# A change to a kernel

A Trainium2 kernel in raw Bass. Each change is traced through the code before it is run; then its result is given, and at the end why.

## The inputs

From the reference program:

~~~python
kernel_name = 'mk_flamingo_gated_d2_seqx_r8_6b66bd'
~~~

The reference program's inputs, by name, type and shape:

~~~text
x: float32 [8, 56, 128]
ctx_1024: float32 [8, 1500, 128]
g_xattn: float32 [2]
g_ffn: float32 [2]
L0_xattn_Wq: float32 [128, 128]
L0_xattn_bq: float32 [128]
L0_xattn_Wk: float32 [128, 128]
L0_xattn_bk: float32 [128]
L0_xattn_Wv: float32 [128, 128]
L0_xattn_bv: float32 [128]
L0_xattn_Wo: float32 [128, 128]
L0_xattn_bo: float32 [128]
L0_ffn_gate_w: float32 [128, 8]
L0_ffn_gate_b: float32 [8]
L0_ffn_w1: float32 [8, 128, 512]
L0_ffn_b1: float32 [8, 512]
L0_ffn_w2: float32 [8, 512, 128]
L0_ffn_b2: float32 [8, 128]
L1_xattn_ln_g: float32 [128]
L1_xattn_ln_b: float32 [128]
L1_xattn_cln_g: float32 [128]
L1_xattn_cln_b: float32 [128]
L1_xattn_Wq: float32 [128, 1024]
L1_xattn_Wkv: float32 [128, 128]
L1_xattn_Wo: float32 [1024, 128]
L1_xattn_Wff1: float32 [128, 1024]
L1_xattn_Wff2: float32 [512, 128]
L1_ffn_w1: float32 [512, 128]
L1_ffn_conv_w: float32 [512, 1, 3]
L1_ffn_conv_b: float32 [512]
L1_ffn_w2: float32 [128, 512]
~~~

## The kernel

This version passes the check below. Parts that the changes do not touch are left out, as marked.

~~~python
import concourse.bass as bass
from concourse import mybir
from contextlib import ExitStack
import struct
B, S, D = 8, 56, 128
NK = 1500
H = 16
KT, NT = 125, 12
HS = H * S
HALF = HS // 2
RT = 2 * S
TOK = B * S
NTT = TOK // RT
CH, NCH = 500, 3
TPC = CH // KT
NH2 = 2 * NT
DK0, DK1 = 8, 64
NE, FF = 8, 512
FC = FF // 128
EPS = 1e-5
KHI_STACKED, KLO_STACKED = 8 * 16, 4 * 16
K0_BANK, K1_BANK, V0_BANK, K1_SECOND = (5, 6, 7), (2, 3, 4), (5, 6, 7), (7, 5, 1)
GATE_BANKS = ((2, 3), (4, 6))
MAX_ROWS_TILE = 7
SUMS_AT = (1, 2)
ADDED_BY_POOL = (4, 8)
LAG = 1
PREPARED = 5
TRIPLE, SINGLE = 3 * S, S
WORD_OF_ONES = struct.unpack("<f", b"\x80\x3f\x80\x3f")[0]
OUT_AT = (8, 10, 14)
RING_S, RING_P = 3, (6, 12)
FREE_ACC = 8
STATS_BY_EXPERT = (22, 10, 6, 10, 10, 10, 10)
CN_AT = (0, 0, 1, 1, 2, 2, 3, 3, 19, 21, 22, 23)
OUT_PARTS = 2
ROUND = 12582912.0
class Layer:
    def __init__(self, n, spare, group, banks, before, beside, first):
        self.n, self.spare, self.group = n, spare, group
        self.rows, self.tiles = 128, HS // 128
        self.nmax = self.tiles * NCH
        self.copies = 2 if n == 0 else 1
        self.split = (self.tiles + 1) // 2 * self.rows
        self.beside_banks = (7, FREE_ACC)
        self.before = self.scheduled(before, banks, 2)
        self.beside = [self.scheduled(beside, self.beside_banks, ahead) for ahead in range(3)]
        self.first = self.scheduled(first, self.beside_banks, 2)
    def scheduled(self, places, banks, most):
        schedule, held, last, turn = [[] for _ in range(NH2)], {}, None, 0
        for p, kind, c, ahead in sorted(places):
            if ahead > most:
                continue
            bank = None
            if kind in "TKV":
                bank, turn = banks[turn % len(banks)], turn + 1
            schedule[p].append((kind, c, ahead, bank, last if kind == "R" else held.get(bank)))
            if bank is not None:
                last = held[bank] = (kind, c, ahead)
        return schedule
    def max_chunk(self, c, b):
        return divmod(c, NCH) if self.n == 0 or (isinstance(b, int) and b == 0) else divmod(c, self.tiles)[::-1]
    def items(self, s):
        if isinstance(s, int) and s == 0:
            return self.first
        return self.beside[sum(exists(s, ahead) for ahead in (1, 2))]
def spread(kind, ahead, places, first=0):
    return [(p, kind, first + c, ahead) for c, p in enumerate(places)]
def evenly(lo, hi, n):
    return [lo + i * (hi - lo + 1) // n for i in range(n)]
def placed(*counts):
    return [p for p, n in enumerate(counts) for _ in range(n)]
# ... lines 73 to 85 left out
ALU = mybir.AluOpType
ACT = mybir.ActivationFunctionType
AX = mybir.AxisListType
def need(eng, sem, value):
    if isinstance(value, int) and value <= 0:
        return
    eng.wait_ge(sem, value)
def steps(eng, step):
    for s in range(2):
        step(s, s)
    with eng.Fori(1, B // 2 - 1) as pair:
        for par in range(2):
            step(2 * pair + par, par)
    for s in range(B - 2, B):
        step(s, s % 2)
def first_queries():
    for h in range(H):
        yield "Q", h
        for rt in range(L1.tiles):
            if min((128 * (rt + 1) - 1) // S + 1, H - 1) == h:
                for c in range(NCH):
                    yield "M", rt * NCH + c
    for c in range(FC):
        yield "F", c
def exists(s, ahead):
    return not isinstance(s, int) or s + ahead < B
def released(A, L, item, b):
    kind, c = item[0], item[1]
    return {"T": (A["tr_evac"], NCH * b + c + 1), "K": (A["klo_ready"], NCH * b + c + 1),
            "V": (A["v_ready"], L.copies * (NCH * b + c + 1)), "R": (A["max_in_q"], 2 * b + 1)}[kind]
def stacks(b, par, each):
    return each // 2 * (b - par) + each
def ctx_count(b, par):
    return 8 * (b - par) + 16
def build(nc, t, out):
    ctx = ExitStack()
    with ctx:
        ctx.enter_context(nc.allow_non_contiguous_dma(reason="biases, a few hundred values each"))
        def sb(name, shape, dt=fp32):
            return ctx.enter_context(nc.sbuf_tensor(name, shape, dt))
        def sem(name):
            return ctx.enter_context(nc.semaphore(name))
        bank = [ctx.enter_context(nc.psum_tensor(f"bank{i}", [128, 512], fp32)) for i in range(8)]
# ... lines 129 to 173 left out
        KS = sb("KS", [128, 2, 4, NK], bf16)
# ... lines 175 to 178 left out
        SP = partial[0:KT].rearrange("p (a n) -> p a n", a=2)
        khi = [halves[:].bitcast(bf16)[:, 0:NK], partial[:].bitcast(bf16)[:, 0:NK]]
        powers = sb("powers", [128, 2, NT])
        QS = sb("QS", [128, B, HS], bf16)
        QB = sb("QB", [128, B, HS], bf16)
        QM = QB
        P = sb("P", [KT, RING_P[0], HALF])
# ... lines 186 to 188 left out
        MB = sb("MB", [128, L0.tiles, 32], bf16)
# ... lines 190 to 201 left out
        def q0(g):
            return O2[:, 4, :].bitcast(bf16)[:, g % 2 * TOK:g % 2 * TOK + TOK]
        def stacked_queries(g, j):
            return QS[:].rearrange("p b (g j q) -> p b g j q", g=4, j=4)[:, :, g, j, :]
        def sT(c):
            return w1[:].rearrange("p e f -> p (e f)")[:, c * TOK:c * TOK + TOK]
        def side_bank(bk, kind, par):
            if bk != FREE_ACC:
                return bank[bk]
            return acc_bank[par if kind == "V" else 1 - par]
        def main_keys(b):
            return KS[:, b % 3 % 2, b % 3 // 2 * 2, :]
        def low_keys(b):
            return KS[:, b % 3 % 2, b % 3 // 2 * 2 + 1, :]
        def probabilities(L, k):
            k = k % RING_P[L.n]
            if k < RING_P[0]:
                return P[:, k, :]
            return w2[0:KT].rearrange("p e c d -> p (e c d)")[:, (k - RING_P[0]) * HALF:(k - RING_P[0] + 1) * HALF]
        def stats_context(b):
            if b < 4:
                return ctxN[:, b % 2]
            free = QS[0:KT].rearrange("p b n -> p (b n)").bitcast(fp32)
            return free[:, b % 2 * NT * 128:(b % 2 + 1) * NT * 128].rearrange("p (t d) -> p t d", d=128)
# ... lines 226 to 233 left out
        E = {k: sem(k) for k in """
# ... lines 235 to 243 left out
        def attention_sems(n):
            names = ("stats_v", "rstd", "shift", "cn_ready", "tr_done", "tr_evac",
                     "kproj", "khi_ready", "klo_ready", "vproj", "v_ready", "max_scores", "max_taken",
                     "max_final", "max_block", "max_row", "max_in_q", "scores", "exps", "pv",
                     "sum0", "sum1", "sums_mm", "sum_shuffled", "sum_rec", "normed", "stats_in0", "stats_in1",
                     "khi_copied0", "khi_copied1", "khi_copied2")
            return {k: sem(f"{k}_{n}") for k in names} \
                | {f"ctx_in{par}": sem(f"ctx_in{par}_{n}") for par in range(2)} \
                | ({f"{k}{par}": sem(f"{k}{par}") for k in ("khi_stacked", "klo_stacked") for par in range(2)} if n == 0 else {})
        A0, A1 = attention_sems(0), attention_sems(1)
        block = ctx.enter_context(nc.Block())
        ctx_h = t["ctx_1024"].rearrange("b (p t) d -> b p t d", t=NT)
        NCONST, NW, NMOE, NX, NBC = [0], [0], [0], [0], [0]
        counts = {"k_in": 0, "w_in": 0, "moe_in": 0, "x_in": 0, "v_in": 0}
        def add_tile(unit, eng, A, b, half, t_):
            need(eng, A["exps"], NH2 * b + 2 * t_ + half + 1)
            if t_ == 1:
                need(eng, A["sums_mm"], b)
            else:
                need(eng, A[f"sum{half}"], (NT - 1) * b + t_ - 1)
            a = probabilities(L1, 2 * t_ + half)
            other = probabilities(L1, half) if t_ == 1 else SP[:, half, :]
            unit.tensor_tensor(SP[:, half, :], a, other, ALU.add).then_inc(A[f"sum{half}"], 1)
        h2 = O2[0:RT, 0:5, :].rearrange("p a n -> p (a n)")[:, 0:NTT * FF].rearrange("p (i f) -> p i f", i=NTT)
        q2 = QS[0:RT, 0:3, :].rearrange("p a n -> p (a n)")[:, 0:NTT * FF].rearrange("p (i f) -> p i f", i=NTT)
        def hqT(c):
            return QB[:, 0:2, :].rearrange("p a n -> p (a n)")[:, c * TOK:c * TOK + TOK]
        def hq_bank(c):
            return bank[(0, 1, 6, 7)[c]][:].bitcast(bf16)[:, 0:TOK]
        @block.sync
        def _(sp):
            def load(dst, src, s, key):
                sp.dma_start(dst, src).then_inc(s, 16)
                counts[key] += 16
# ... lines 278 to 285 left out
            def fetch(b):
                sp.dma_start(xT[:, b % 2], t["ctxT"][b]).then_inc(A0[f"ctx_in{b % 2}"], 16)
# ... lines 288 to 297 left out
            def stack(b):
                par = b % 2
                need(sp, A0["klo_ready"], NCH * (b + 1))
                need(sp, A0["scores"], NH2 * (b - 1))
                for g in range(4):
                    sp.dma_start(KS[64:96, par, g, :], klo[32 * g:32 * g + 32, :]).then_inc(A0[f"klo_stacked{par}"], 16)
                for g in range(4):
                    for r in range(2):
                        sp.dma_start(KS[32 * r:32 * r + 32, par, g, :], khi[par][32 * g:32 * g + 32, :])\
                            .then_inc(A0[f"khi_stacked{par}"], 16)
# ... lines 308 to 357 left out
            def fetch1(b):
                need(sp, A1["cn_ready"], NT * (b - 1))
                sp.dma_start(ctxN[:, b % 2], ctx_h[b]).then_inc(A1[f"ctx_in{b % 2}"], 16)
            def fetch_stats(b):
                need(sp, A1["stats_v"], 8 * (b - 2) + 1 if b >= 6 else 0)
                sp.dma_start(stats_context(b), ctx_h[b]).then_inc(A1[f"stats_in{b % 2}"], 16)
            def copy_khi(b):
                sp.wait_ge(A1["khi_ready"], NCH * (b + 1))
                sp.dma_start(low_keys(b)[0:64], main_keys(b)[0:64]).then_inc(A1[f"khi_copied{b % 3}"], 16)
# ... lines 367 to 382 left out
        BC_IN = 16 * (2 * 2 + 2 + 7 + 4)
        filled = {}
        @block.gpsimd
        def _(pool):
            def put(name, dst, value):
                nc.gpsimd.memset(dst, value).then_inc(fill, 1)
                filled[name] = max(filled.values(), default=0) + 1
                pool.wait_ge(fill, filled[name])
            put("wq0", wq0[:, :, 3, :], 0.0)
            put("bq0", bq0[96:128, :], 0.0)
            put("half", powers[:, 0], -0.5)
            put("three_halves", powers[:, 1], 1.5)
            def estimate_rstd(var, r, tmp, n, width, done):
                p = slice(0, n)
                def step(ins):
                    ins.then_inc(done[0], 1)
                    done[1] += 1
                    need(pool, done[0], done[1])
                step(nc.gpsimd.tensor_tensor(r, var, powers[p, 0, 0:width], ALU.pow))
                step(nc.gpsimd.tensor_tensor(tmp, var, r, ALU.mult))
                step(nc.gpsimd.tensor_tensor(tmp, tmp, r, ALU.mult))
                step(nc.gpsimd.tensor_tensor(tmp, tmp, powers[p, 0, 0:width], ALU.mult))
                step(nc.gpsimd.tensor_tensor(tmp, tmp, powers[p, 1, 0:width], ALU.add))
                return nc.gpsimd.tensor_tensor(r, r, tmp, ALU.mult)
            token_steps = [E["rstd_step"], 0]
            def token_rstd(k):
                row = [sm1[0:RT, i, :] for i in range(5)]
                pool.wait_ge(E["var_ready"], k + 1)
                estimate_rstd(row[2], row[4], row[3], RT, NTT, token_steps).then_inc(E["rstd_ready"], 1)
                pool.wait_ge(E["rstd_ready"], k + 1)
            def context_rstd(b, par):
                r = [*(st_work[0:KT, par, k, :] for k in range(4)), *(stb[0:KT, b, k, :] for k in range(2))]
                need(pool, A1["stats_v"], 8 * (b + 1))
                estimate_rstd(r[2], r[5], r[3], KT, NT, [A1["rstd"], 6 * b]).then_inc(A1["rstd"], 1)
                need(pool, A1["rstd"], 6 * (b + 1))
                nc.gpsimd.tensor_tensor(r[4], r[0], r[5], ALU.mult).then_inc(A1["shift"], 1)
                need(pool, A1["shift"], b + 1)
            def sum_tiles(s, first, end):
                for t_ in range(first, end):
                    add_tile(nc.gpsimd, pool, A1, s, 0, t_)
                    if t_ in ADDED_BY_POOL:
                        add_tile(nc.gpsimd, pool, A1, s, 1, t_)
                need(pool, A1["sum0"], (NT - 1) * s + end - 1)
            def max_rows(A, b):
                pool.wait_ge(A["max_final"], b + 1)
                need(pool, A["max_row"], 2 * b)
                nc.gpsimd.tensor_tensor(MB[:], mx[:][..., None].broadcast_to([128, L0.tiles, 32]),
                                        mmask1[:][:, None, :].broadcast_to([128, L0.tiles, 32]), ALU.mult)\
                    .then_inc(A["max_block"], 1)
            token_rstd(0)
            pool.wait_ge(A0["max_scores"], 1)
            put("KS0", KS[96:128].rearrange("p a g n -> p (a g n)").bitcast(fp32), WORD_OF_ONES)
            put("VS0", values_[:].rearrange("p (m n) -> p m n", n=40)[:, :, 24:32], 1.0)
            put("ones", ones[:], 1.0)
            pool.wait_ge(v_in, counts["v_in"])
            for b in range(B):
                max_rows(A0, b)
            context_rstd(0, 0)
            context_rstd(1, 1)
            token_rstd(1)
            pool.wait_ge(E["z_ready"], 2)
            for b in range(3):
                put("KS1", low_keys(b)[64:128].bitcast(fp32), WORD_OF_ONES)
            context_rstd(2, 0)
            pool.wait_ge(E["expert_added"], 1)
            put("QB1", QB[96:128].rearrange("p b n -> p (b n)").bitcast(fp32), 0.0)
            for b in range(3, B):
                context_rstd(b, b % 2)
            token_rstd(2)
# ... lines 452 to 459 left out
        def _(v):
            count = {}
            def signal(ins, key="vector_chain"):
                count[key] = count.get(key, 0) + 1
                ins.then_inc(E[key], 1)
            def link(ins, key="vector_chain"):
                signal(ins, key)
                v.wait_ge(E[key], count[key])
# ... lines 468 to 487 left out
            def item(A, L, kind, c, bk, b, par):
                cols = slice(c * CH, c * CH + CH)
                if kind == "K":
                    need(v, A["khi_ready"], NCH * b + c + 1)
                    if L.n == 0:
                        need(v, A[f"klo_stacked{1 - par}"], stacks(b - 1, 1 - par, KLO_STACKED))
                        nc.vector.scalar_tensor_tensor(klo[:, cols], side_bank(bk, kind, par)[:, 0:CH], bk0[:, 0:1], khi[par][:, cols],
                                                       ALU.add, ALU.subtract).then_inc(A["klo_ready"], 1)
                    else:
                        low = main_keys(b)[64:128, cols]
                        nc.vector.tensor_tensor(low, side_bank(bk, kind, par)[64:128, 0:CH], low, ALU.subtract).then_inc(A["klo_ready"], 1)
                elif kind == "M":
                    need(v, A["max_scores"], L.nmax * b + c + 1)
                    rt, j = L.max_chunk(c, b)
                    if c == 0:
                        need(v, A["max_final"], b)
                    nc.vector.tensor_reduce(mxc[:, rt * NCH + j:rt * NCH + j + 1], bank[(c + par) % 2][:, 0:CH], AX.X, ALU.max)\
                        .then_inc(A["max_taken"], 1)
                    if c == L.nmax - 1:
                        need(v, A["max_taken"], L.nmax * (b + 1))
                        need(v, A["max_block"], b)
                        nc.vector.tensor_reduce(mx[0:L.rows, 0:L.tiles],
                                                mxc[0:L.rows, 0:L.nmax].rearrange("p (r c) -> p r c", c=NCH), AX.X, ALU.max)\
                            .then_inc(A["max_final"], 1)
            def normalise0(b, par):
                A, acc = A0, acc_bank[par]
                need(v, A["pv"], NT * (b + 1))
                need(v, A["normed"], b)
                for lo, hi, row in ((0, TRIPLE, 24), (TRIPLE, TRIPLE + SINGLE, 16)):
                    nc.vector.stream_shuffle(rsum[:, lo:hi], acc[:, lo:hi], [row] * 32).then_inc(A["sum_shuffled"], 1)
                need(v, A["sum_shuffled"], 2 * (b + 1))
                nc.vector.reciprocal(rsum[:, 0:224], rsum[:, 0:224]).then_inc(A["sum_rec"], 1)
                need(v, A["sum_rec"], b + 1)
                nc.vector.tensor_tensor(O2[:, 0:4, bass.ds(b * S, S)], acc[:, 0:224].rearrange("p (a q) -> p a q", q=S),
                                        rsum[:, 0:224].rearrange("p (a q) -> p a q", q=S), ALU.mult).then_inc(A["normed"], 1)
            def normalise(A, L, b, par, parts=1):
                n_ = HS * L.group // 128 // parts
                need(v, A["sums_mm"], b + 1)
                for part in range(parts):
                    cols = slice(part * n_, part * n_ + n_)
                    nc.vector.reciprocal(rsum[:, cols], bank[7][:, cols]).then_inc(A["sum_rec"], 1)
                    need(v, A["sum_rec"], b + 1 + part)
                    if part == 0:
                        need(v, A["pv"], NT * (b + 1))
                    nc.vector.tensor_tensor(O2[:, part * n_ // S:(part + 1) * n_ // S, bass.ds(b * S, S)],
                                            acc_bank[par][:, cols].rearrange("p (a q) -> p a q", q=S),
                                            rsum[:, cols].rearrange("p (a q) -> p a q", q=S), ALU.mult)\
                        .then_inc(A["normed"], 1)
            def stats1(b, k):
                A = A1
                if k < NT:
                    if k == 0:
                        if b < 4:
                            v.wait_ge(A[f"ctx_in{b % 2}"], ctx_count(b, b % 2))
                        else:
                            v.wait_ge(A[f"stats_in{b % 2}"], 16 * (b // 2 - 1))
                    ins = nc.vector.bn_stats(st6[0:KT, k, :], stats_context(b)[:, k, :])
                    if k == NT - 1:
                        ins.then_inc(A["stats_v"], 1)
                    return
                need(v, A["stats_v"], 8 * b + 1)
                need(v, A["shift"], b - 1)
                f = [st6[0:KT, :, k] for k in range(6)]
                r = [st_work[0:KT, b % 2, k, :] for k in range(4)]
                steps = [0]
                def step(ins):
                    steps[0] += 1
                    ins.then_inc(A["stats_v"], 1)
                    need(v, A["stats_v"], 8 * b + 1 + steps[0])
                step(nc.vector.tensor_tensor(r[1], f[1], f[4], ALU.subtract))
                step(nc.vector.tensor_tensor(r[0], f[1], f[4], ALU.add))
                step(nc.vector.tensor_scalar(r[0], r[0], -0.5, None, ALU.mult))
                step(nc.vector.tensor_tensor(r[1], r[1], r[1], ALU.mult))
                step(nc.vector.tensor_tensor(r[2], f[2], f[5], ALU.add))
                step(nc.vector.tensor_scalar(r[2], r[2], 1.0 / D, EPS, ALU.mult, ALU.add))
                step(nc.vector.scalar_tensor_tensor(r[2], r[1], 0.25, r[2], ALU.mult, ALU.add))
                assert steps[0] == 7
            def output_weights():
                v.wait_ge(moe_in, counts["moe_in"])
                nc.vector.tensor_scalar(bvb, ones[:, 0:RT], bv0[:, 0:1], None, ALU.mult).then_inc(E["wo0_ready"], 1)
                for j in range(4):
                    nc.vector.tensor_scalar(wo0[:, j, :], woT[:], qmask[:, j:j + 1], None, ALU.mult).then_inc(E["wo0_ready"], 1)
            def step(A, L, s, par):
                for p in range(NH2):
                    if p == SUMS_AT[L.n] and not (isinstance(s, int) and s == 0):
                        if L.n == 0:
                            normalise0(s - 1, 1 - par)
                        else:
                            normalise(A, L, s - 1, 1 - par)
                        if L.n == 0 and isinstance(s, int) and s == B - 1:
                            output_weights()
                    if L.n == 1 and p == 1 and s > 0:
                        add_tile(nc.vector, v, A, s - 1, 1, NT - 1)
                    for kind, c, ahead, bk, _ in L.items(s)[p]:
                        item(A, L, kind, c, bk, s + ahead, (par + ahead) % 2)
                    if L.n == 0 and isinstance(s, int) and s == B - 1:
                        parts = [(b, k) for b in range(2) for k in range(NT + 1)]
                        for b, k in parts[p * len(parts) // NH2:(p + 1) * len(parts) // NH2]:
                            stats1(b, k)
                    t_, odd = divmod(p - 3, 2)
                    if L.n == 1 and odd == 0 and t_ >= 1 and t_ not in ADDED_BY_POOL:
                        add_tile(nc.vector, v, A, s, 1, t_)
            def prepare(A, L, places):
                for items in places:
                    for kind, c, b, bk, _ in items:
                        item(A, L, kind, c, bk, b, b)
            v.wait_ge(w_in, counts["w_in"])
            for g in range(4):
                v.wait_ge(E["q0_hi"], g + 1)
                link(nc.vector.scalar_tensor_tensor(q0(g)[32:64, :], q0_bank[g][32:64, 0:TOK], bq0[32:64, g:g + 1],
                                                    q0(g)[32:64, :], ALU.add, ALU.subtract), "q0_lo")
                for j in (1, 2, 3):
                    last = nc.vector.tensor_scalar(stacked_queries(g, j), q0(g).rearrange("p (b q) -> p b q", b=B),
                                                   qmask[:, j:j + 1], None, ALU.mult)
                signal(last, "q0_stacked")
            for c in range(NCH):
                item(A0, L0, "K", c, K0_BANK[c], 0, 0)
            for c in range(L0.nmax):
                item(A0, L0, "M", c, None, 0, 0)
            for c in range(NCH):
                item(A0, L0, "K", c, K1_BANK[c], 1, 1)
            for s in range(B):
                step(A0, L0, s, s % 2)
            normalise0(B - 1, 1)
            v.wait_ge(E["tanh_ready"], 1)
            v.wait_ge(E["wo0_done"], 1)
            ob = moe[:]
            link(nc.vector.tensor_tensor(ob, bank[0][0:RT, :].rearrange("p (i d) -> p i d", i=NTT),
# ... lines 616 to 621 left out
            def col(k):
                return sm1[0:RT, 8 + k, :]
            def bc(a):
                return a[:, :, None].broadcast_to([RT, NTT, NE])
# ... lines 626 to 633 left out
            def first_best(s, o):
                link(nc.vector.tensor_reduce(col(3), s, AX.X, ALU.max))
                link(nc.vector.tensor_tensor(t_, s, bc(col(3)), ALU.is_equal))
                link(nc.vector.tensor_tensor(t_, t_, iota8[:], ALU.mult))
                link(nc.vector.tensor_reduce(col(4), t_, AX.X, ALU.max))
                link(nc.vector.tensor_tensor(o, iota8[:], bc(col(4)), ALU.is_equal))
# ... lines 640 to 647 left out
            def add_expert(e):
                v.wait_ge(E["expert_out"], e + 1)
                for i in range(NTT):
                    y = bank[6][0:RT, i * 128:i * 128 + 128]
                    if e == 0:
                        last = nc.vector.tensor_scalar(moe[:, i, :], y, m_[:, i, e:e + 1], None, ALU.mult)
                    else:
                        last = nc.vector.scalar_tensor_tensor(moe[:, i, :], y, m_[:, i, e:e + 1], moe[:, i, :],
                                                              ALU.mult, ALU.add)
                link(last, "expert_added")
            def weigh(e):
                if e >= 2:
                    v.wait_ge(E["xw_tr"], e - 1)
                signal(nc.vector.tensor_tensor(xw[:, e % 2], z[:], w_[:, :, e:e + 1].broadcast_to([RT, NTT, 128]), ALU.mult),
                       "xw_ready")
            def weight_means():
                v.wait_ge(bc_in, BC_IN)
                for k, w in enumerate((bw1[:], bw2[:].rearrange("p c d -> p (c d)"))):
                    signal(nc.vector.tensor_reduce(wqs[:, k:k + 1], w, AX.X, ALU.add, apply_absolute_value=True), "wabs_ready")
            def ternary():
                v.wait_ge(E["wmean_done"], 1)
                link(nc.vector.tensor_scalar(wqs[:, 2:4], bank[7][:, 0:2], 1.0 / (D * FF), EPS, ALU.mult, ALU.max), "wmean_read")
                link(nc.vector.reciprocal(wqs[:, 4:6], wqs[:, 2:4]))
                for k, w in enumerate((bw1[:], bw2[:].rearrange("p c d -> p (c d)"))):
                    link(nc.vector.tensor_scalar(w, w, wqs[:, 4 + k:5 + k], ROUND, ALU.mult, ALU.add))
                    link(nc.vector.tensor_scalar(w, w, ROUND, 1.0, ALU.subtract, ALU.min))
                    if k == 0:
                        link(nc.vector.tensor_scalar(w, w, -1.0, wqs[:, 2:3], ALU.max, ALU.mult))
                    else:
                        link(nc.vector.tensor_scalar(bw2t[:].rearrange("p c d -> p (c d)"), w, -1.0, None, ALU.max))
# ... lines 678 to 698 left out
            for i in range(NTT):
                last = nc.vector.scalar_tensor_tensor(x[:, i, :], bank[6][0:RT, i * 128:i * 128 + 128], col(6)[:, i:i + 1],
                                                      x[:, i, :], ALU.mult, ALU.add)
            link(last, "expert_added")
            layernorm(x, z, 2, twice=True)
            for c in range(NCH):
                item(A1, L1, "K", c, K1_SECOND[c], 1, 1)
            def query(h):
                v.wait_ge(E["q1_hi"], h + 1)
                q = slice(h * S, h * S + S)
                signal(nc.vector.tensor_tensor(QB[0:64, :, q], q1_bank[h % 3][0:64, 0:TOK].rearrange("p (b q) -> p b q", b=B),
                                               QS[0:64, :, q], ALU.subtract), "q1_lo")
            def gate(c):
                v.wait_ge(E["ff_tanh"], c + 1)
                e1, hb, gb = O2[:, c, :], *(bank[i][:, 0:TOK] for i in GATE_BANKS[c % 2])
                link(nc.vector.scalar_tensor_tensor(e1, e1, 1.0, gb, ALU.add, ALU.mult))
                link(nc.vector.scalar_tensor_tensor(sT(c), e1, 0.5, hb, ALU.mult, ALU.mult), "ff_silu")
            for kind, c in first_queries():
                if kind == "Q":
                    query(c)
                elif kind == "M":
                    item(A1, L1, "M", c, None, 0, 0)
                else:
                    gate(c)
            for s in range(B):
                step(A1, L1, s, s % 2)
            add_tile(nc.vector, v, A1, B - 1, 1, NT - 1)
            normalise(A1, L1, B - 1, 1, OUT_PARTS)
            v.wait_ge(E["out1_done"], 1)
            link(nc.vector.scalar_tensor_tensor(x[:], bank[0][0:RT, :].rearrange("p (i d) -> p i d", i=NTT), tgates[0:RT, 1:2],
                                                x[:], ALU.mult, ALU.add))
            layernorm(x, z, 3)
            def row_scale(inv):
                link(nc.vector.tensor_scalar(inv, inv, EPS, 1.0 / 127.0, ALU.max, ALU.mult))
                link(nc.vector.reciprocal(sm1[0:RT, 20, :], inv))
                return sm1[0:RT, 20, :]
            inv = sm1[0:RT, 21, :]
            link(nc.vector.tensor_reduce(inv, z[:], AX.X, ALU.max, apply_absolute_value=True))
            sc = row_scale(inv)
            for i in range(NTT):
                last = nc.vector.tensor_scalar(z[:, i], z[:, i], sc[:, i:i + 1], ROUND, ALU.mult, ALU.add)
            link(last)
            link(nc.vector.tensor_scalar(z[:], z[:], ROUND, 127.0, ALU.subtract, ALU.min))
            for i in range(NTT):
                last = nc.vector.tensor_scalar(moe[:, i], z[:, i], -128.0, inv[:, i:i + 1], ALU.max, ALU.mult)
            link(last, "xq_ready")
            for c in range(FC + 1):
                if c < FC:
                    v.wait_ge(E["conv_centre"], c + 1)
                    hb, d = (a.rearrange("p (b q) -> p b q", b=B) for a in (bank[2 + c][:, 0:TOK], uT[:, 0, c, :]))
                    signal(nc.vector.scalar_tensor_tensor(d[:, :, 1:S], hb[:, :, 0:S - 1], convw[:, c, 0:1], d[:, :, 1:S],
                                                          ALU.mult, ALU.add), "conv_left")
                if c > 0:
# ... lines 752 to 786 left out
        def _(a):
            def done(ins, key):
                ins.then_inc(E[key], 1)
            def item(A, L, kind, c, bk, b, par):
                cols = slice(c * CH, c * CH + CH)
                if kind == "T":
                    need(a, A["tr_done"], NCH * b + c + 1)
                    nc.scalar.activation(xT[:, par, cols], side_bank(bk, kind, par)[:, 0:CH], ACT.Identity, bias=lng[:, 3:4],
                                         scale=lng[:, 2:3]).then_inc(A["tr_evac"], 1)
                elif kind == "K":
                    need(a, A["kproj"], NCH * b + c + 1)
                    if L.n == 0:
                        if c == 0:
                            need(a, A["max_scores"], L.nmax * (b - 1))
                            need(a, A[f"khi_stacked{par}"], stacks(b - 2, par, KHI_STACKED))
                        ins = nc.scalar.activation(khi[par][:, cols], side_bank(bk, kind, par)[:, 0:CH], ACT.Identity, bias=bk0[:, 0:1])
                    else:
                        ins = nc.scalar.copy(main_keys(b)[:, cols], side_bank(bk, kind, par)[:, 0:CH])
                    ins.then_inc(A["khi_ready"], 1)
                elif kind == "V":
                    need(a, A["vproj"], NCH * b + c + 1)
                    if L.n == 0:
                        src = side_bank(bk, kind, par)[0:KT, :].rearrange("p (m n) -> p m n", n=64)
                        dst = VS0[:, par, c * TPC:c * TPC + TPC].rearrange("p t (h k) n -> p (t h) k n", h=2)
                        nc.scalar.copy(dst[:, :, :, 0:24], src[:, :, 0:48].rearrange("p m (k n) -> p m k n", k=2))\
                            .then_inc(A["v_ready"], 1)
                        nc.scalar.copy(dst[:, :, :, 32:40], src[:, :, 48:64].rearrange("p m (k n) -> p m k n", k=2))\
                            .then_inc(A["v_ready"], 1)
                    else:
                        nc.scalar.copy(VS1[:, par, c * TPC:c * TPC + TPC, 0:DK1],
                                       side_bank(bk, kind, par)[0:KT, :].rearrange("p (t n) -> p t n", t=TPC)[:, :, DK1:128])\
                            .then_inc(A["v_ready"], 1)
                elif kind in "RS":
                    half = "RS".index(kind)
                    lo, hi = ((0, L.split), (L.split, HS))[half]
                    need(a, A["max_row"], 2 * b + half + 1)
                    nc.scalar.copy((QS, QB)[L.n][L.spare:L.spare + 32, bass.ds(b, 1), lo:hi].rearrange("p o n -> p (o n)"),
                                   (bank[7], acc_bank[par])[half][L.spare:L.spare + 32, 0:hi - lo])\
                        .then_inc(A["max_in_q"], 1)
            def normalise(b, tiles):
                a.wait_ge(A1["shift"], b + 1)
                need(a, A1[f"ctx_in{b % 2}"], ctx_count(b, b % 2))
                need(a, A1["tr_done"], NCH * (b - 1))
                for t_ in tiles:
                    nc.scalar.activation(cn[b % 2][:, t_, :], ctxN[:, b % 2, t_, :], ACT.Identity,
                                         bias=stb[0:KT, b, 0, t_:t_ + 1], scale=stb[0:KT, b, 1, t_:t_ + 1])\
                        .then_inc(A1["cn_ready"], 1)
            def step(A, L, scale, s, par):
                for k in range(NH2):
                    need(a, A["scores"], NH2 * s + k + 1)
                    old = k // 2 - RING_P[L.n] // 2
                    need(a, A["pv"], NT * s + old + 1)
                    if L.n == 1:
                        need(a, A[f"sum{k % 2}"], (NT - 1) * s + (max(old, 1) if old >= 0 else old + 1))
                    nc.scalar.activation(probabilities(L, k), score_bank[k % RING_S][0:KT, 0:HALF], ACT.Exp, scale=scale)\
                        .then_inc(A["exps"], 1)
                    if k >= 1:
                        for kind, c, ahead, bk, _ in L.items(s)[k - 1]:
                            item(A, L, kind, c, bk, s + ahead, (par + ahead) % 2)
                    if L.n == 0 and isinstance(s, int) and s == B - 1 and k >= NH2 - NT // 2:
                        first = 2 * (k - NH2 + NT // 2)
                        normalise(0, (first, first + 1))
                    if L.n == 1 and exists(s, 3) and k in CN_AT:
                        normalise(s + 3, [t_ for t_, at in enumerate(CN_AT) if at == k])
            def prepare(A, L, places):
                for items in places:
                    for kind, c, b, bk, _ in items:
                        item(A, L, kind, c, bk, b, b)
# ... lines 855 to 858 left out
            def mask(g):
                a.wait_ge(E["q0_lo"], g + 1)
                done(nc.scalar.activation(stacked_queries(g, 0), q0(g).rearrange("p (b q) -> p b q", b=B), ACT.Identity,
                                          scale=qmask[:, 0:1]), "q0_masked")
# ... lines 863 to 891 left out
            def weighed(e):
                a.wait_ge(E["xw_tr"], e + 1)
                if e >= 2:
                    a.wait_ge(E["up_done"], FC * (e - 2) + FC)
                done(nc.scalar.copy(xwT[:, e % 2, :], bank[e % 2][:, 0:TOK]), "xwT_ready")
            weighed(0)
            for e in range(NE):
                for c in range(FC):
                    if c == 0 and e >= 2:
                        a.wait_ge(E["expert_out"], e - 1)
                    a.wait_ge(E["up_done"], FC * e + c + 1)
# ... lines 903 to 916 left out
            def query(h):
                a.wait_ge(E["q1_proj"], h + 1)
                done(nc.scalar.copy(QS[:, :, h * S:h * S + S], q1_bank[h % 3][:, 0:TOK].rearrange("p (b q) -> p b q", b=B)),
                     "q1_hi")
            def gate(c):
                a.wait_ge(E["ff_proj"], c + 1)
                done(nc.scalar.activation(O2[:, c, :], bank[GATE_BANKS[c % 2][1]][:, 0:TOK], ACT.Tanh, scale=0.5), "ff_tanh")
# ... lines 924 to 949 left out
        def _(pe):
            def done(ins, key):
                ins.then_inc(E[key], 1)
            def tokens_transposed(src, dst):
                for i in range(NTT):
                    last = nc.tensor.transpose(dst[:, i * RT:i * RT + RT], src[:, i, :], ident[0:RT, 0:RT])
                return last
            def item(A, L, kind, c, bk, after, b, par):
                if after is not None:
                    need(pe, *released(A, L, after, after[2]))
                elif bk == FREE_ACC:
                    need(pe, A["normed"], b - (1 if kind == "V" else 2))
                elif kind in "TKV" and L.n == 1:
                    need(pe, A["sum_rec"], b - (1 if kind == "V" else 2))
                if kind == "T":
                    if c == 0:
                        need(pe, A["cn_ready"], NT * (b + 1))
                    for k in range(TPC):
                        last = nc.tensor.transpose(side_bank(bk, kind, par)[:, k * KT:k * KT + KT], cn[par][:, c * TPC + k, :],
                                                   ident[0:KT, 0:KT])
                    last.then_inc(A["tr_done"], 1)
                elif kind == "K":
                    if L.n == 1:
                        need(pe, A["tr_evac"], NCH * b + c + 1)
                    elif c == 0:
                        need(pe, A[f"ctx_in{par}"], ctx_count(b, par))
                    nc.tensor.matmul(side_bank(bk, kind, par)[:, 0:CH], wkT[:] if L.n == 0 else wk1[:].rearrange("p a n -> p (a n)"),
                                     xT[:, par, c * CH:c * CH + CH], start=True, stop=True).then_inc(A["kproj"], 1)
                elif kind == "V":
                    if L.n == 1:
                        need(pe, A["klo_ready"], NCH * b + c + 1)
                    for k in range(TPC):
                        kk = (c * TPC + k) * KT
                        last = nc.tensor.matmul(side_bank(bk, kind, par)[0:KT, k * 128:k * 128 + 128], xT[:, par, kk:kk + KT],
                                                wvT[:] if L.n == 0 else wv1[:], start=True, stop=True)
                    last.then_inc(A["vproj"], 1)
                elif kind == "M":
                    rt, j = L.max_chunk(c, b)
                    need(pe, A["max_taken"], L.nmax * b + c - 1)
                    if L.n == 1 and rt == 0:
                        need(pe, A["klo_ready"], NCH * b + j + 1)
                    if L.n == 0 and rt == 0:
                        need(pe, A["khi_ready"], NCH * b + j + 1)
                    rows, keys = slice(rt * L.rows, rt * L.rows + L.rows), slice(j * CH, j * CH + CH)
                    nc.tensor.matmul(bank[(c + par) % 2][:, 0:CH],
                                     (QM if L.n == 0 else QS)[:, bass.ds(b, 1), rows].rearrange("p o n -> p (o n)"),
                                     khi[par][:, keys] if L.n == 0 else main_keys(b)[:, keys],
                                     start=True, stop=True).then_inc(A["max_scores"], 1)
                elif kind == "R":
                    need(pe, A["max_block"], b + 1)
                    need(pe, A["normed"], b - 1)
                    for rt in range(L.tiles):
                        half, col = divmod(rt * L.rows, L.split)
                        last = nc.tensor.matmul((bank[7], acc_bank[par])[half][L.spare:L.spare + 32, col:col + L.rows],
                                                MB[0:L.rows, rt, :], identb[0:L.rows, 0:L.rows], start=True, stop=True,
                                                tile_position=(0, L.spare))
                        if col + L.rows == L.split or rt == L.tiles - 1:
                            last.then_inc(A["max_row"], 1)
            def scores(A, L, b, par, k):
                t_, half = divmod(k, 2)
                need(pe, A["exps"], NH2 * b + k + 1 - RING_S)
                if k == 0:
# ... lines 1012 to 1019 left out
                if L.n == 0:
                    for j in range(2):
                        g = 2 * half + j
                        last = nc.tensor.matmul(dst[0:KT, j * 224:j * 224 + 224], KS[:, par, g, keys],
                                                QS[:, bass.ds(b, 1), g * 224:g * 224 + 224].rearrange("p o n -> p (o n)"),
                                                start=True, stop=True)
                else:
                    cols = slice(half * HALF, half * HALF + HALF)
                    nc.tensor.matmul(dst[0:KT, 0:HALF], main_keys(b)[:, keys],
                                     QS[:, bass.ds(b, 1), cols].rearrange("p o n -> p (o n)"), start=True, stop=False)
# ... lines 1030 to 1032 left out
            def values(A, L, b, par, t_):
                need(pe, A["exps"], NH2 * b + 2 * t_ + 2)
                if t_ == 0:
                    need(pe, A["v_ready"], L.copies * NCH * (b + 1))
                    need(pe, A["normed"], b - 1)
                if L.n == 0:
                    for lo, n_, first in ((0, TRIPLE, 0), (TRIPLE, SINGLE, 8)):
                        for g in range(4):
                            half, k = divmod(g, 2)
                            col = k * TRIPLE if lo == 0 else 2 * TRIPLE + k * SINGLE
                            last = nc.tensor.matmul(acc_bank[par][32 * g:32 * g + 32, lo:lo + n_],
                                                    VS0[:, par, t_, g, first:first + 32],
                                                    probabilities(L, 2 * t_ + half)[:, col:col + n_],
                                                    start=(t_ == 0 and lo == 0), stop=(t_ == NT - 1),
                                                    tile_position=(0, 32 * g), skip_group_check=True)
                    last.then_inc(A["pv"], 1)
                    return
                n_ = HS * L.group // 128
                for g in range(128 // L.group):
                    half, col = divmod(g * n_, HALF)
                    rows = slice(L.group * g, L.group * g + L.group)
                    p = probabilities(L, 2 * t_ + half)[:, col:col + n_]
                    last = nc.tensor.matmul(acc_bank[par][rows, 0:n_], VS1[:, par, t_, 0:DK1], p,
                                            start=(t_ == 0), stop=(t_ == NT - 1), tile_position=(0, L.group * g),
                                            skip_group_check=True)
                last.then_inc(A["pv"], 1)
            def sums(b, par):
                A = A1
                for half in range(2):
                    need(pe, A[f"sum{half}"], (NT - 1) * (b + 1))
                for g in range(2):
                    last = nc.tensor.matmul(bank[7][64 * g:64 * g + 64, 0:HALF], ones[0:KT, 0:64], SP[:, g, :],
                                            start=True, stop=True, tile_position=(0, 64 * g), skip_group_check=True)
                last.then_inc(A["sums_mm"], 1)
            def attend(A, L, s, par, output):
                if isinstance(s, int) and s == 0:
                    scores(A, L, s, par, 0)
                    scores(A, L, s, par, 1)
                for p in range(NH2):
                    if L.n == 1 and p == SUMS_AT[1] and s > 0:
                        sums(s - 1, 1 - par)
                    if p + 2 < NH2:
                        scores(A, L, s, par, p + 2)
                    elif exists(s, 1):
                        scores(A, L, s + 1, 1 - par, p + 2 - NH2)
                    for kind, c, ahead, bk, after in L.items(s)[p]:
                        if after is not None:
                            after = (*after[0:2], s + after[2])
                        item(A, L, kind, c, bk, after, s + ahead, (par + ahead) % 2)
                    if L.n == 0:
                        t_, odd = divmod(p - 1 - LAG, 2)
                        if odd == 0 and t_ >= 0:
                            values(A, L, s, par, t_)
                        elif odd == 0 and not (isinstance(s, int) and s == 0):
                            values(A, L, s - 1, 1 - par, NT + t_)
                    elif p % 4 == 1:
                        for t_ in ((p - 5) // 2, (p - 5) // 2 + 1):
                            if t_ >= 0:
                                values(A, L, s, par, t_)
                            elif s > 0:
                                values(A, L, s - 1, 1 - par, NT + t_)
                    if isinstance(s, int) and s == B - 1 and p in OUT_AT:
                        output(OUT_AT.index(p))
                if not exists(s, 1):
                    for t_ in (range((NH2 - 2 - LAG) // 2 + 1, NT) if L.n == 0 else range(NT - 2, NT)):
                        values(A, L, s, par, t_)
            def prepare(A, L, places):
                for items in places:
                    for kind, c, b, bk, after in items:
                        item(A, L, kind, c, bk, after, b, b)
# ... lines 1103 to 1132 left out
            def output0(i):
                pe.wait_ge(E["wo0_ready"], 5)
                nc.tensor.matmul(bank[0][0:RT, i * 128:i * 128 + 128], bvb, woT[:], start=(i == 0), stop=False,
                                 skip_group_check=True)
                pe.wait_ge(A0["normed"], 2 * i + 2)
                for j in range(4):
                    last = nc.tensor.matmul(bank[0][0:RT, i * 128:i * 128 + 128], O2[:, j, i * RT:i * RT + RT], wo0[:, j, :],
                                            start=False, stop=(j == 3), skip_group_check=True)
                if i == NTT - 1:
                    done(last, "wo0_done")
# ... lines 1143 to 1154 left out
            def down(e):
                if e >= 1:
                    pe.wait_ge(E["expert_added"], e)
                pe.wait_ge(E["hidden_ready"], FC * e + FC)
                for i in range(NTT):
                    for c in range(FC):
                        last = nc.tensor.matmul(bank[6][0:RT, i * 128:i * 128 + 128], hT[:, e % 2, c, i * RT:i * RT + RT],
                                                w2[:, e, c, :], start=(i == 0 and c == 0), stop=(c == FC - 1),
                                                skip_group_check=True)
                done(last, "expert_out")
            prepare(A1, L1, L1.before[3:PREPARED])
            need(pe, A1["v_ready"], NCH)
            def weighed(e):
                pe.wait_ge(E["xw_ready"], e + 1)
                if e >= 2:
                    pe.wait_ge(E["xwT_ready"], e - 1)
                done(tokens_transposed(xw[:, e % 2], bank[e % 2]), "xw_tr")
# ... lines 1172 to 1204 left out
            def query(h):
                if h >= 3:
                    pe.wait_ge(E["q1_lo"], h - 2)
                done(nc.tensor.matmul(q1_bank[h % 3][:, 0:TOK], wq1[:, h].rearrange("p a n -> p (a n)"), zT[:],
                                      start=True, stop=True), "q1_proj")
            def gate(c):
                pe.wait_ge(E["q1_lo"], H)
                if c >= 2:
                    pe.wait_ge(E["ff_silu"], c - 1)
                nc.tensor.matmul(bank[GATE_BANKS[c % 2][0]][:, 0:TOK], wff1[:, c, :], zT[:], start=True, stop=True)
                done(nc.tensor.matmul(bank[GATE_BANKS[c % 2][1]][:, 0:TOK], wff1[:, FC + c, :], zT[:], start=True, stop=True), "ff_proj")
# ... lines 1216 to 1230 left out
            def output1(i):
                for k in (*range(H // 2, H // 2 + FC), *range(H // 2)):
                    if k == 0:
                        pe.wait_ge(A1["normed"], 2 * i + 2)
                    elif i == NTT - 1 and k < H // 2 and k % (H // 2 // OUT_PARTS) == 0:
                        pe.wait_ge(A1["normed"], 2 * i + 2 + k // (H // 2 // OUT_PARTS))
                    lhsT = O2[:, k, i * RT:i * RT + RT] if k < H // 2 else sT(k - H // 2)[:, i * RT:i * RT + RT]
                    rhs = wo1[:, k, :] if k < H // 2 else wff2[:, k - H // 2, :]
                    last = nc.tensor.matmul(bank[0][0:RT, i * 128:i * 128 + 128], lhsT, rhs, start=(i == 0 and k == H // 2),
                                            stop=(k == H // 2 - 1), skip_group_check=True)
                if i == NTT - 1:
                    done(last, "out1_done")
# ... lines 1243 to 1265 left out
            for c in range(FC):
                pe.wait_ge(E[("hqT_even", "hqT_odd")[c % 2]], c // 2 + 1)
                for i in range(NTT):
                    last = nc.tensor.matmul(bank[2][0:RT, i * 128:i * 128 + 128], hqT(c)[:, i * RT:i * RT + RT],
                                            bw2t[:, c, :], start=(i == 0 and c == 0), stop=(c == FC - 1), skip_group_check=True)
            done(last, "lin2_done")
def kernel(**inputs):
# ... lines 1273 to 1285 left out
    arrays["c_mmask1"] = -np.tile(np.arange(32) == 0, (128, 1)).astype(np.float32)
    arrays["c_iota8"] = np.tile(np.arange(NE, 0, -1, dtype=np.float32), (RT, NTT, 1))
    arrays["c_iota1"] = np.tile(np.arange(1, NE + 1, dtype=np.float32), (RT, NTT, 1))
    nc = bacc.Bacc("TRN2", target_bir_lowering=False, num_devices=1)
    t = {k: nc.dram_tensor(f"in_{k}", a.shape, mybir.dt.from_np(a.dtype), kind="ExternalInput").ap()
         for k, a in arrays.items()}
    out = nc.dram_tensor("out", (B, S, D), fp32, kind="ExternalOutput").ap()
# ... lines 1293 to 1296 left out
~~~

## The check

Each version is built for the chip and then run in the instruction-level simulator with its race detector on. The run must end, and the outputs must be finite and agree with the reference within bounds. A version can fail by a data race, a semaphore race, a deadlock, NaN or inf, wrong values, a read of memory that it has not written, or a refusal by the build. The simulator fills memory that was never written with NaN and refuses most reads of bytes that still belong to an earlier tile. The race detector takes semaphore waits and drains, with what follows from them, as order. Queue order serves between TensorE's matmuls and transposes, except in the row-tile case below; on another engine it does not order a compute instruction's write after an earlier compute instruction's read, whatever the distance. It also counts as data races, when nothing orders them, two engines on one PSUM bank and 32-partition quadrant, reads included; two matmuls from different row tiles of one tiling mode into one bank and quadrant; and two Pool instructions in which different Q7 cores both read or both write the same 16 partitions, the cores being counted from each operand's start partition. A wait on an engine's compute instruction covers its earlier compute instructions. Most reads of SBUF or PSUM bytes last written under another tensor's name are refused, padding included.

## Change 1, to the kernel above

~~~diff
--- before.py
+++ after.py
@@ -23,7 +23,6 @@
 GATE_BANKS = ((2, 3), (4, 6))
 MAX_ROWS_TILE = 7
 SUMS_AT = (1, 2)
-ADDED_BY_POOL = (4, 8)
 LAG = 1
 PREPARED = 5
 TRIPLE, SINGLE = 3 * S, S
@@ -420,9 +419,9 @@
             def sum_tiles(s, first, end):
                 for t_ in range(first, end):
                     add_tile(nc.gpsimd, pool, A1, s, 0, t_)
-                    if t_ in ADDED_BY_POOL:
-                        add_tile(nc.gpsimd, pool, A1, s, 1, t_)
-                need(pool, A1["sum0"], (NT - 1) * s + end - 1)
+                    add_tile(nc.gpsimd, pool, A1, s, 1, t_)
+                for half in range(2):
+                    need(pool, A1[f"sum{half}"], (NT - 1) * s + end - 1)
             def max_rows(A, b):
                 pool.wait_ge(A["max_final"], b + 1)
                 need(pool, A["max_row"], 2 * b)
@@ -523,6 +522,7 @@
             def normalise(A, L, b, par, parts=1):
                 n_ = HS * L.group // 128 // parts
                 need(v, A["sums_mm"], b + 1)
+                need(v, A["normed"], b)
                 for part in range(parts):
                     cols = slice(part * n_, part * n_ + n_)
                     nc.vector.reciprocal(rsum[:, cols], bank[7][:, cols]).then_inc(A["sum_rec"], 1)
@@ -576,17 +576,12 @@
                             normalise(A, L, s - 1, 1 - par)
                         if L.n == 0 and isinstance(s, int) and s == B - 1:
                             output_weights()
-                    if L.n == 1 and p == 1 and s > 0:
-                        add_tile(nc.vector, v, A, s - 1, 1, NT - 1)
                     for kind, c, ahead, bk, _ in L.items(s)[p]:
                         item(A, L, kind, c, bk, s + ahead, (par + ahead) % 2)
                     if L.n == 0 and isinstance(s, int) and s == B - 1:
                         parts = [(b, k) for b in range(2) for k in range(NT + 1)]
                         for b, k in parts[p * len(parts) // NH2:(p + 1) * len(parts) // NH2]:
                             stats1(b, k)
-                    t_, odd = divmod(p - 3, 2)
-                    if L.n == 1 and odd == 0 and t_ >= 1 and t_ not in ADDED_BY_POOL:
-                        add_tile(nc.vector, v, A, s, 1, t_)
             def prepare(A, L, places):
                 for items in places:
                     for kind, c, b, bk, _ in items:
@@ -722,7 +717,6 @@
                     gate(c)
             for s in range(B):
                 step(A1, L1, s, s % 2)
-            add_tile(nc.vector, v, A1, B - 1, 1, NT - 1)
             normalise(A1, L1, B - 1, 1, OUT_PARTS)
             v.wait_ge(E["out1_done"], 1)
             link(nc.vector.scalar_tensor_tensor(x[:], bank[0][0:RT, :].rearrange("p (i d) -> p i d", i=NTT), tgates[0:RT, 1:2],
@@ -1060,6 +1054,7 @@
                 A = A1
                 for half in range(2):
                     need(pe, A[f"sum{half}"], (NT - 1) * (b + 1))
+                need(pe, A["sum_rec"], b)
                 for g in range(2):
                     last = nc.tensor.matmul(bank[7][64 * g:64 * g + 64, 0:HALF], ones[0:KT, 0:64], SP[:, g, :],
                                             start=True, stop=True, tile_position=(0, 64 * g), skip_group_check=True)
~~~

### Trace

1. The hunks, in order.
 - Hunk 1 deletes `ADDED_BY_POOL`.
 - Hunk 2, `sum_tiles`: Pool issues both halves for every `t_`, then waits on `sum0` and `sum1`. It touches `SP`, `P`, the `w2` ring slots and `exps`.
 - Hunk 3, `normalise`: adds `need(v, A["normed"], b)`. It concerns `rsum`.
 - Hunk 4, Vector `step`: removes the add of tile 11 of `s - 1` at `p == 1` and the odd-p adds, with their waits on `exps`, `sums_mm` and `sum1`.
 - Hunk 5 removes the last `add_tile` on Vector before the final `normalise`.
 - Hunk 6, `sums` on TensorE: adds `need(pe, A["sum_rec"], b)`. It concerns bank 7.

2. Is the deleted name still used? The two uses printed, in `sum_tiles` and in Vector's `step`, go with it. The call site of `sum_tiles` is in lines 452 to 459, left out. Half 0 is added only by Pool in the printed code, so the calls that gave half 0 its 11 adds per batch now give half 1 the same 11.

3. Counts of `sum1`. For batch 0, t=1 waits `sums_mm` 0, which is skipped, then `exps` 4, and raises `sum1` to 1. t=2 waits `sum1` 1, and t=11 waits 10 and raises it to 11. For b=3, t=1 waits `exps` 72+2+1+1=76 and `sums_mm` 3; t=11 waits 33+10=43 and reaches 44. For b=7 the last value is 88. `sums` waits `(NT - 1) * (b + 1)`: 11, 44, 88. All increments of `sum1` now come from one engine, so no wait can be met by a mixture.

4. Can Pool read or write wrongly on `SP`? The accumulator `SP[:, half, :]` is read and written in place, each add waiting for the previous one. The first add of the next batch waits `sums_mm` b, hence the matmuls that read `SP`. Operands are `partial[0:KT]`, `P` and `w2[0:KT]`, all SBUF and all starting at partition 0. Core k keeps its own 16 partitions in every add, so the Trainium skill's warning (GPSIMD Engine Reference) about consecutive Pool instructions across cores does not bite. Pool has no PSUM operand here.

5. Is a probability slot overwritten before Pool has read it? The exp waits `A[f"sum{k % 2}"], (NT - 1) * s + (max(old, 1) if old >= 0 else old + 1)`. The L1 ring has 12 slots, six tiles per half. At s=0, k=13: old=0, so it waits `sum1` 1, the add that reads tiles 0 and 1. At k=23: old=5, `sum1` 5. At s=4, k=1: old=-6, `sum1` 44-5=39=33+6, which is tile 6 of batch 3. The slot's `pv` wait is untouched. The closing lines hold whichever engine increments.

6. Does the new Pool order deadlock? Pool needs exp 2t+1 and then 2t+2. Exp 12 of a batch needs the t=1 add, which needs only the first exps and `sums_mm` of the previous batch. `sums(s - 1)` stands on TensorE at p=2, after scores 2 and 3 of batch s, and needs tile 11 of s-1, whose exps have scores issued in step s-1. Its added wait, `sum_rec` b, needs `normalise(b - 1)`, which needs `sums(b - 1)` and the `pv` of b-1; the last `values(b - 1)` come at p=1 of step b, earlier on TensorE. No cycle.

7. `rsum`: the reciprocal of batch b overwrites what the multiply of b-1 read. The skill's vector pages say a same-engine read-after-write is not made safe by the pipeline flush, and the check does not order a write after an earlier read. `need(v, A["normed"], b)` covers it: b=1 waits 1, b=7 waits 7. In the final call two parts use disjoint columns, `part * n_` onward, and `normed` is waited on once, before either.

8. Bank 7 between the reciprocal's read and the next `sums`: formerly the chain went through Vector's `sum1`. Now `sums(b)` waits `sum_rec` b. At b=1 it waits 1, the reciprocal of batch 0; at b=7 it waits 7. The next write is ordered after that read.

9. Bank 7 also carries side tiles in layer 1: `self.beside_banks = (7, FREE_ACC)`. Is the evacuation of the last side tile of step s ordered before `sums(s)`, at p=2 of step s+1? ScalarE evacuations: scores k=2 and 3 of step s+1 wait `exps` 24(s+1) and 24(s+1)+1. The first exp of step s+1 follows the items of place 22 on ScalarE's queue. Those reads are ordered.

10. The Vector evacuation is the `K` item, which reads `side_bank(...)[64:128, 0:CH]` and increments `klo_ready`. Before the change, tile 11's add on Vector stood after all these and reached TensorE by `sum1`; that path is gone. `sum_rec` b, with b=s, reaches only the normalise of s-1, issued at p=2 of step s and so before the later `K` items. The `after` chain remains: a later tile on bank 7 in the step waits `released`, which for `K` is `klo_ready`. If a `V` or `T` follows the last `K` on bank 7, TensorE has waited. If a `K` is last there, the `after` chain does not order its read before `sums(s)`.

11. The places are in lines 73 to 85, left out; nine tiles alternate over two banks starting at 7, so the ninth is on bank 7. With the `V` tiles last in the step, the chain closes. Since `sum_rec` s must be met by the first bank 7 tile, no tile there can come before `sums` in a step. The suspicion stays open on the unseen schedule; no printed line proves it a fault.

12. The same for `FREE_ACC`: `K` of s+2 uses the bank in which `values(s + 1)` start at p=5 of step s+1. The first bank 7 tile of step s+1 waits `sum_rec` s+1, whose reciprocal follows every step-s item on Vector. If that tile stands no later than p=5, `values` is ordered; a later `V` or `T` on the accumulator bank closes it too.

13. Step 0: `sums(0)` has `sum_rec` 0, skipped. Bank 7's earlier use by `K1_SECOND` is read by Vector before `query`, and TensorE waits `q1_lo` for all 16 heads in `gate`. Closed. The last `normalise` waits `sums_mm` 8, reached from `sum1` 88 by Pool, so the removed trailing add leaves no gap.

14. Weighing. Values are the same additions in the same order. Counts, ring waits and progress close. The two orders that directly depended on Vector's adds, `rsum` and the reciprocal's read of bank 7, are replaced by explicit waits. The riskiest access is the matmul of `sums` into bank 7 after a Vector `K` read, closed by the `after` wait in `item` if the unseen places put a later tile there. The forecast is a pass, with a data race on that PSUM bank as the main alternative.

Verdict before the run: it passes the check (chance of passing: 62 in 100).

### Result

The version passed the check. It also gave the right result on a Trainium2 chip.

## Why change 1 passed

A near version failed with a data race:

~~~text
PsumBankConflict: PSUM bank conflict (core 0): PE WRITE(bank7) and the earlier DVE READ(bank7) both use PSUM bank 7, partitions 0-31, and nothing orders them: the earlier instruction is DVE instruction #760 and engine PE is only synchronized with DVE instructions through #759.
Prior Instruction I-2547 : DVE Reciprocal wait:S[sums_mm_1]>=7 out=[dt.float32@rsum_set:[[448, 128], [1, 448]]] in=[dt.float32@bank7_set:[[512, 128], [1, 448]]]  update:S[sum_rec_1]++1
[cut]
~~~

From that version to this one:

~~~diff
--- before.py
+++ after.py
@@ -523,4 +523,5 @@
                 n_ = HS * L.group // 128 // parts
                 need(v, A["sums_mm"], b + 1)
+                need(v, A["normed"], b)
                 for part in range(parts):
                     cols = slice(part * n_, part * n_ + n_)
@@ -1054,4 +1055,5 @@
                 for half in range(2):
                     need(pe, A[f"sum{half}"], (NT - 1) * (b + 1))
+                need(pe, A["sum_rec"], b)
                 for g in range(2):
                     last = nc.tensor.matmul(bank[7][64 * g:64 * g + 64, 0:HALF], ones[0:KT, 0:64], SP[:, g, :],
~~~

Moving every `SP[:, 1, :]` add to Pool removes a path by which TensorE learned of Vector's progress. In the kernel before the change, Vector's adds stood on its queue after `normalise`, and `sums` waits on their `sum1`. A wait on an engine's compute instruction covers its earlier compute instructions (rule from the check), so the reciprocal's read of bank 7 was ordered before the next `sums`. For `sums` of b=7, Pool's `sum1` does not carry that Vector read.

The near version lacks two waits. Its message names DVE Reciprocal with `sums_mm_1` >= 7, which is `normalise` for b=6, reading bank 7; PE is synchronized only through the instruction before it. The PE write is likely `sums` for b=7, whose call is in left-out lines. Smaller b is likely covered by a side tile: its `need(pe, A["sum_rec"], ...)` orders that reciprocal, while the last step has no batch ahead.

Here `need(pe, A["sum_rec"], b)` waits for 7 at b=7, reached by that reciprocal. `need(v, A["normed"], b)` orders the overwrite of `rsum` after the previous multiply's read; at b=7 the reciprocal wait does not cover that multiply. No run shows that line missing alone. The bank rule comes from the check and the message; the PSUM page also makes such overlap a hardware error.

The trace in hindsight. The forecast was right. Step 8 decided it: it found the lost `sum1` chain and closed it with `sum_rec`, 7 at b=7, exactly the pair in the near version's message. Step 7 closed `rsum` soundly. Step 3 swaps the order of the first add's waits: in `add_tile` the `exps` wait comes before `sums_mm`, which changes nothing. 

Steps 10 to 12 left open a Vector `K` read of a side bank against a later `sums` or `values`; they rest on a guess about the left-out places (nine tiles, `V` last). The simulator pass shows that the built schedule orders them, without showing by which line. Step 2 rests on the left-out call of `sum_tiles`; the correct result supports it. Step 14 ranked the `K` read riskiest, though the access shown to break was the reciprocal's read.

To carry over. When work moves off an engine whose semaphore also told TensorE that the engine's earlier PSUM reads were finished, check each such read and each reused scratch buffer for a wait that replaces it, especially in the last trip, where prefetch tiles and their waits are absent.
